# A change to a kernel

A Trainium2 kernel in raw Bass. Each change is traced through the code before it is run; then its result is given, and at the end why.

## The inputs

From the reference program:

~~~python
kernel_name = 'mk_conv_preact_d1_conv_nchw128_r4_14a504'
_drawn_inputs = setup_inputs
def setup_inputs(seed: int=0):
    np.random.seed(seed)
    _w = jnp.asarray
    def _rec_inputs():
        import jax
        import jax.numpy as jnp
        _gk = jax.random.key(seed)
        x = -0.0003957 + 1 * jax.random.normal(jax.random.fold_in(_gk, 1), (32, 32, 56, 56), jnp.float32)
        return x
    x = _rec_inputs()
    def _L0_conv_setup():
        import jax, jax.numpy as jnp
        import numpy as np
        DILATED_KS = (7, 7)
        SCALING = 1.0
        GROUPS = 1
        STRIDE = (1, 1)
        PADDING = (3, 3)
        def construct_kernel(weight, P):
            Hk, Wk = DILATED_KS
            lim_h, lim_w = (Hk // 2, Wk // 2)
            O, Cg, K = weight.shape
            ph = jnp.clip(P[0] * SCALING, -lim_h, lim_h) + lim_h
            pw = jnp.clip(P[1] * SCALING, -lim_w, lim_w) + lim_w
            ih = jnp.floor(ph).astype(jnp.int32)
            iw = jnp.floor(pw).astype(jnp.int32)
            rh = ph - ih
            rw = pw - iw
            cidx = jnp.broadcast_to(jnp.arange(Cg)[:, None], (Cg, K))
            kern = jnp.zeros((O, Cg, Hk, Wk), dtype=weight.dtype)
            corners = [(0, 0, (1 - rh) * (1 - rw)), (0, 1, (1 - rh) * rw), (1, 0, rh * (1 - rw)), (1, 1, rh * rw)]
            for di, dj, frac in corners:
                kern = kern.at[:, cidx, ih + di, iw + dj].add(weight * frac[None], mode='drop')
            return kern
        key = jax.random.key(seed)
        k1, k2, k3, k4 = jax.random.split(key, 4)
        x = jax.random.normal(k1, (32, 32, 56, 56), dtype=jnp.float32)
        weight = jax.random.normal(k2, (32, 32, 9), dtype=jnp.float32) * 0.05
        P = jax.random.normal(k3, (2, 32, 9), dtype=jnp.float32)
        bias = jax.random.normal(k4, (32,), dtype=jnp.float32) * 0.05
        return {'x': x, 'weight': weight, 'P': P, 'bias': bias}
    _L0_conv_all = _L0_conv_setup()
    _L0_conv_in = {k: v for k, v in _L0_conv_all.items() if k in ('weight', 'P', 'bias')}
    del _L0_conv_all
    return {'x': x, 'L0_conv_weight': _L0_conv_in['weight'], 'L0_conv_P': _L0_conv_in['P'], 'L0_conv_bias': _L0_conv_in['bias']}
def setup_inputs(seed=0):
    import zlib
    import numpy as np
    out = dict(_drawn_inputs(seed))
    spreads = {}
    factors = {}
    for name, (base, spread) in spreads.items():
        noise = np.random.default_rng([zlib.crc32(name.encode()), seed]).standard_normal(out[name].shape)
        drawn = base * np.exp(spread * noise) if base else spread * noise
        out[name] = jnp.asarray(drawn.astype(out[name].dtype))
    for name, factor in factors.items():
        out[name] = (out[name] * factor).astype(out[name].dtype)
    return out
~~~

## The kernel

This version passes the check below.

~~~python
import concourse.bass as bass
from concourse import mybir
from contextlib import ExitStack
BATCH, CH, SIDE = 32, 32, 56
TAPS = 7
POINTS = 9
GROUPS = 4
ROWS = SIDE // GROUPS
PER = 2
UNITS = BATCH // PER
PLANE = ROWS * SIDE
PAD = TAPS // 2
WPAD = 64
QW = SIDE // 4
QS = QW + 1
N = PER * ROWS * QW
SLOTS = ROWS + 1
XLINES = PER * SLOTS
HALF = 64
X_SCALE = 256.0
W_SCALE = 2048.0
EPS = 1e-5
RING = 4
WINDOW = (2, 1, 0, 3)
STREAMS = [(1, 1), (1, 0), (1, 2), (0, 1), (0, 0), (0, 2), (2, 1), (2, 0), (2, 2)]
NS = len(STREAMS)
BATCHES = [(0, 1), (1, 2), (3, 1), (4, 2), (6, 1), (7, 2)]
THIRDS = 3
DIFFS = 4
NORMS = 2
OUTS = 6
NEWTON = 5
DMA = 16
LOAD = PER * GROUPS * DMA
SHIFTS = GROUPS * DMA
CHUNKS = 3
CP = CH * CHUNKS
def build(nc, x, weight, P, bias, out):
    fp32 = mybir.dt.float32
    fp16 = mybir.dt.float16
    i32 = mybir.dt.int32
    ALU = mybir.AluOpType
    ACT = mybir.ActivationFunctionType
    AX = mybir.AxisListType
    ctx = ExitStack()
    with ctx:
        def sb(name, shape, dt):
            return ctx.enter_context(nc.sbuf_tensor(name, shape, dt))
        def ps(name, shape):
            return ctx.enter_context(nc.psum_tensor(name, shape, fp32))
        def sem(name):
            return ctx.enter_context(nc.semaphore(name))
        xraw = sb("xraw", [128, RING * PER, PLANE], fp32)
        junk = sb("junk", [128, 2, PER, PLANE], fp16)
        moments = sb("moments", [128, 2 * PER], fp32)
        ssq = moments[:, 0:PER]
        xsum = moments[:, PER:2 * PER]
        negmean = sb("negmean", [128, PER], fp32)
        var = sb("var", [128, PER], fp32)
        rinv = sb("rinv", [128, PER], fp32)
        rtmp = sb("rtmp", [128, PER], fp32)
        scale = sb("scale", [128, PER], fp32)
        offset = sb("offset", [128, PER], fp32)
        xn = sb("xn", [128, 2, 2, XLINES, WPAD // 2], fp32)
        d = sb("d", [128, 2, XLINES, WPAD // 2], fp32)
        e = sb("e", [128, 3, 2, XLINES, QS], fp32)
        xs = sb("xs", [128, 2, NS, 2, SLOTS, QS, PER], fp16)
        xb = sb("xb", [128, 2, NS, 2, SLOTS, QS, PER], fp16)
        eo = sb("eo", [128, N, 2], fp32)
        part = sb("part", [128, 2, N, 2], fp32)
        result = sb("result", [128, 2, PER * PLANE], fp32)
        wnat = sb("wnat", [CH, CH * POINTS], fp32)
        pts = sb("pts", [CP, 2, CHUNKS], fp32)
        offs = sb("offs", [CP, 24], fp32)
        hat = sb("hat", [CP, CHUNKS, 24], fp32)
        ident = sb("ident", [CH, CH], fp32)
        eye = sb("eye", [128, 128], fp32)
        fold = sb("fold", [128, 128], fp32)
        own = sb("own", [CP, CH], fp32)
        diag = sb("diag", [CP, CHUNKS, 16, CH], fp32)
        cols = sb("cols", [CP, CHUNKS, 8, CH], fp32)
        kern = sb("kern", [128, 4, 2, 2, HALF], fp32)
        sums4 = sb("sums4", [128, 5, 2, 2, HALF], fp32)
        w = sb("w", [128, 2, NS, 2, 2, HALF], fp16)
        wmax = sb("wmax", [CH, 1], fp32)
        srow = sb("srow", [1, 5], fp32)
        scales = sb("scales", [128, 3], fp32)
        biascol = sb("biascol", [128, 1], fp32)
        ones = sb("ones", [1, 128], fp32)
        unused = sb("unused", [1, 1], fp32)
        zeros = sb("zeros", [128, 512], fp16)
        ps_eo = ps("ps_eo", [128, 2, 512])
        ps_x = ps("ps_x", [128, 2, 512])
        ps_y = ps("ps_y", [128, 2, 512])
        ps_s = ps("ps_s", [128, 2, 512])
        STAT = 400
        var_ps = ps_eo[:, 0, STAT:STAT + PER]
        mean_ps = ps_eo[:, 0, STAT + PER:STAT + 2 * PER]
        x_loaded = [sem(f"x_loaded_{r}") for r in range(RING)]
        stored = [sem("stored_even"), sem("stored_odd")]
        weights_loaded = sem("weights_loaded")
        points_loaded = sem("points_loaded")
        bias_loaded = sem("bias_loaded")
        shifted = [[sem(f"shifted_{'even' if par == 0 else 'odd'}_{b}") for b in range(THIRDS)] for par in range(2)]
        sum_ready = sem("sum_ready")
        negmean_ready = sem("negmean_ready")
        ssq_ready = sem("ssq_ready")
        folded = sem("folded")
        var_ready = sem("var_ready")
        rinv_ready = sem("rinv_ready")
        newton = sem("newton")
        normalised = sem("normalised")
        last_group_normalised = sem("last_group_normalised")
        differenced = sem("differenced")
        hi_ready = sem("hi_ready")
        lo_ready = sem("lo_ready")
        conv_done = sem("conv_done")
        m11_passed = sem("m11_passed")
        eo_ready = sem("eo_ready")
        seeded = sem("seeded")
        combined = sem("combined")
        eye_built = sem("eye_built")
        own_built = sem("own_built")
        fold_built = sem("fold_built")
        offs_built = sem("offs_built")
        ones_built = sem("ones_built")
        ident_built = sem("ident_built")
        zeros_built = sem("zeros_built")
        xn_zeroed = sem("xn_zeroed")
        ends_zeroed = sem("ends_zeroed")
        edges_zeroed = sem("edges_zeroed")
        hats = sem("hats")
        diag_ready = sem("diag_ready")
        cols_ready = sem("cols_ready")
        weights_turned = sem("weights_turned")
        wmax_ready = sem("wmax_ready")
        wmax_row = sem("wmax_row")
        srow_step = sem("srow_step")
        scales_in_psum = sem("scales_in_psum")
        scales_ready = sem("scales_ready")
        kern_in_psum = sem("kern_in_psum")
        kern_ready = sem("kern_ready")
        filt_summed = sem("filt_summed")
        whi_ready = sem("whi_ready")
        wlo_ready = sem("wlo_ready")
        marked = sem("marked")
        block = ctx.enter_context(nc.Block())
        def image(r, m):
            return xraw[:, r * PER + m, :]
        def dram_rows(t, u, m, g):
            return t[bass.ds(u * PER + m, 1), :, GROUPS - 1 - g::GROUPS, :].rearrange("m c n w -> (m c) n w")
        def fetch(queue, u, r, m, g):
            queue.dma_start(image(r, m)[32 * g:32 * g + 32, :].rearrange("c (n w) -> c n w", w=SIDE),
                            dram_rows(x, u, m, g)).then_inc(x_loaded[r], DMA)
        def mean_fold(u):
            return 2 * u + 1
        def var_fold(u):
            return 2 * u + 2
        def put(queue, u, par, m, g):
            queue.dma_start(dram_rows(out, u, m, g),
                            result[32 * g:32 * g + 32, par, PLANE * m:PLANE * (m + 1)].rearrange(
                                "c (n w) -> c n w", w=SIDE)).then_inc(stored[par], DMA)
        def last_store(queue, first):
            queue.wait_ge(combined, OUTS * UNITS)
            for m in range(PER):
                for g in (first, first + 2):
                    put(queue, UNITS - 1, (UNITS - 1) % 2, m, g)
        def width(s):
            return QS - 1 if STREAMS[s] in ((1, 1), (1, 2), (2, 1), (2, 2)) else QS
        def stream(s, par, count):
            i, j = STREAMS[s]
            if j != 1:
                return e[:, i].rearrange("p s (m n) q -> p s m (n q)", m=PER)
            src = xn[:, par, 0] if i == 1 else d[:, i // 2]
            return src[:, :, 1:2 * width(s):2].rearrange("p (m n) q -> p m n q", m=PER)
        def halves(par, n, s, count):
            if count == 1:
                return xs[:, par, s, n, :, 0:width(s)].rearrange("p n q m -> p m n q")
            return xs[:, par, s:s + count, n].rearrange("p s n q m -> p s m (n q)")
        def both(ap, step):
            return bass.AP(tensor=ap.tensor, offset=ap.offset, ap=[ap.ap[0], [step, 2], *ap.ap[1:]])
        def bank(s):
            if s in (0, 3, 6):
                return ps_s[:, s // 6, 0:N]
            return {1: ps_eo, 4: ps_x, 7: ps_y}[s - (s % 3 == 2)][:, (s % 3) - 1, 0:N]
        def pair_of(t):
            return t[:, :, 0:N].rearrange("p k n -> p n k")
        def two_phases(flat, k):
            return flat.rearrange("p (n k) -> p n k", k=4)[:, :, k::2]
        SUMS = [((1, 2), 0, 1), ((3, 4), 3, 3)]
        PURE = [(0, 4), (1, 7)]
        def filters(n):
            if n == 0:
                return sums4[:, 4:5], slice(0, 1)
            if n == 1:
                return sums4[:, 0:2], slice(1, 3)
            if n == 2:
                return kern[:, 0::2], slice(4, 6)
            if n == 3:
                return sums4[:, 2:4], slice(3, 7, 3)
            return kern[:, 1::2], slice(7, 9)
        FILTER_STEPS = 5
        FILTER_OF = (1, 2, 2, 4, 3, 3, 4, 5, 5)
        def flat(ap):
            return ap.rearrange("p s a b c -> p s (a b c)")
        @block.sync
        def _(sp):
            def load(u, r, groups=range(GROUPS)):
                for m in range(PER):
                    for g in groups:
                        fetch(sp, u, r, m, g)
            def store(u, par):
                sp.wait_ge(combined, OUTS * u + OUTS)
                for m in range(PER):
                    for g in range(GROUPS):
                        put(sp, u, par, m, g)
            load(0, 0, (0, 1))
            load(1, 1)
            sp.dma_start(biascol[:, :], bias.rearrange("(a c b) -> a c b", a=1, b=1)
                         .broadcast_to([GROUPS, CH, 1])).then_inc(bias_loaded, DMA)
            load(2, 2)
            load(3, 3)
            with sp.Fori(0, UNITS // RING - 1) as it:
                for h in range(RING):
                    u = it * RING + h
                    sp.wait_ge(seeded, 2 * u + 2)
                    sp.wait_ge(last_group_normalised, NORMS * u + NORMS)
                    load(u + RING, h)
                    store(u, h % 2)
            for u in range(UNITS - RING, UNITS - 1):
                store(u, u % 2)
            last_store(sp, 0)
            for par in range(2):
                sp.wait_ge(stored[par], LOAD * (UNITS // 2))
        @block.scalar
        def _(act):
            for m in range(PER):
                for g in (2, 3):
                    fetch(act, 0, 0, m, g)
            act.wait_ge(ones_built, 1)
            act.activation(unused[:, :], ones[:, 0:1], ACT.Abs_reciprocal_sqrt)
            def sums(u, r, nth):
                act.wait_ge(x_loaded[r], LOAD * (nth + 1))
                if not isinstance(u, int) or u > 0:
                    act.wait_ge(folded, mean_fold(u - 1))
                for m in range(PER):
                    last = act.activation(junk[:, r % 2, m, :], image(r, m), ACT.Identity, accum_out=xsum[:, m:m + 1])
                last.then_inc(sum_ready, 1)
            def squares(u, r):
                act.wait_ge(negmean_ready, u + 1)
                if not isinstance(u, int) or u > 0:
                    act.wait_ge(folded, var_fold(u - 1))
                for m in range(PER):
                    last = act.activation(junk[:, r % 2, m, :], image(r, m), ACT.Square, bias=negmean[:, m:m + 1],
                                          accum_out=ssq[:, m:m + 1])
                last.then_inc(ssq_ready, 1)
            def root(u):
                act.wait_ge(var_ready, u + 1)
                act.activation(rinv[:, :], var[:, :], ACT.Abs_reciprocal_sqrt).then_inc(rinv_ready, 1)
            def normalise(u, r, first=False):
                act.wait_ge(newton, NEWTON * (u + 1))
                if not first:
                    act.wait_ge(differenced, DIFFS * (u - 1))
                    act.wait_ge(hi_ready, NS * (u - 1))
                    act.wait_ge(lo_ready, NS * (u - 1))
                for m in range(PER):
                    act.activation(xn[0:96, r % 2, :, SLOTS * m + 1:SLOTS * m + 1 + ROWS, 1:1 + SIDE // 2],
                                   image(r, m)[0:96, :].rearrange("p (n w k) -> p k n w", n=ROWS, k=2),
                                   ACT.Identity, bias=offset[0:96, m:m + 1],
                                   scale=scale[0:96, m:m + 1]).then_inc(normalised, 1)
            def high(u, par, s, count, first=False):
                if s == 0:
                    act.wait_ge(normalised, NORMS * (u + 1))
                    act.wait_ge(last_group_normalised, NORMS * (u + 1))
                else:
                    act.wait_ge(differenced, DIFFS * u + {1: 1, 3: 2, 4: 3, 6: 2, 7: 4}[s])
                if not first:
                    act.wait_ge(conv_done, NS * (u - 2) + s + count)
                act.activation(halves(par, 0, s, count), stream(s, par, count), ACT.Copy).then_inc(hi_ready, count)
            def middle(u, first=False):
                act.wait_ge(conv_done, NS * u + 1)
                if first:
                    act.wait_ge(marked, 3)
                else:
                    act.wait_ge(combined, OUTS * (u - 1) + 4)
                act.activation(bank(6), bank(0), ACT.Copy).then_inc(m11_passed, 1)
            def gather(u, first=False):
                act.wait_ge(conv_done, NS * u + 3)
                if not first:
                    act.wait_ge(combined, OUTS * (u - 1) + 4)
                act.activation(eo[:, :, :], pair_of(ps_eo), ACT.Identity, bias=biascol[:, 0:1],
                               scale=scales[:, 1:2]).then_inc(eo_ready, 1)
            def seed(u, r, k, first=False):
                if first:
                    act.wait_ge(marked, k + 1)
                else:
                    act.wait_ge(combined, OUTS * (u - 1) + (3, 6)[k])
                photo = xraw[:, PER * r:PER * (r + 1), :].rearrange("p m (n k) -> p m n k", k=4)[:, :, :, k::2]
                act.activation(pair_of((ps_x, ps_y)[k]).rearrange("p (n m) k -> p m n k", m=PER), photo,
                               ACT.Copy, scale=scales[:, 2:3]).then_inc(seeded, 1)
            def step(u, h, nth, nxt, stats, early, first=False, second=False):
                a = 1 - h % 2
                if nxt:
                    high(u + 1, a, *BATCHES[0], first=first)
                    high(u + 1, a, *BATCHES[1], first=first)
                middle(u, first)
                seed(u, h, 0, first)
                if stats and not first:
                    squares(u + 2, (h + 2) % RING)
                gather(u, first)
                if early and not first:
                    sums(u + 3, (h + 3) % RING, nth)
                if nxt:
                    high(u + 1, a, *BATCHES[2], first=first)
                    high(u + 1, a, *BATCHES[3], first=first)
                if first:
                    squares(2, 2)
                if nxt:
                    high(u + 1, a, *BATCHES[4], first=first)
                    high(u + 1, a, *BATCHES[5], first=first)
                if first:
                    sums(3, 3, nth)
                seed(u, h, 1, first)
                if stats:
                    root(u + 2)
                    normalise(u + 2, (h + 2) % RING)
            sums(0, 0, 0)
            squares(0, 0)
            root(0)
            act.wait_ge(xn_zeroed, 6)
            normalise(0, 0, first=True)
            def filter_high(n):
                act.wait_ge(filt_summed, (3, 1, 0, 2, 0)[n])
                act.wait_ge(kern_ready, 2)
                src, dst = filters(n)
                act.activation(flat(w[:, 0, dst]), flat(src), ACT.Copy).then_inc(whi_ready, 1)
            act.wait_ge(edges_zeroed, 2)
            high(0, 0, *BATCHES[0], first=True)
            filter_high(0)
            filter_high(1)
            high(0, 0, *BATCHES[1], first=True)
            sums(1, 1, 0)
            filter_high(2)
            filter_high(3)
            filter_high(4)
            for batch in BATCHES[2:]:
                high(0, 0, *batch, first=True)
            squares(1, 1)
            root(1)
            sums(2, 2, 0)
            normalise(1, 1, first=True)
            act.wait_ge(bias_loaded, DMA)
            for h in range(RING):
                step(h, h, (h + 3) // RING, True, True, True, first=h == 0)
            with act.Fori(1, UNITS // RING - 1) as it:
                for h in range(RING):
                    step(it * RING + h, h, it + (h + 3) // RING, True, True, True)
            for h in range(RING):
                u = UNITS - RING + h
                step(u, h, (u + 3) // RING, u + 1 < UNITS, u + 2 < UNITS, u + 3 < UNITS)
            last_store(act, 1)
        @block.vector
        def _(dve):
            def mean(u):
                dve.wait_ge(folded, mean_fold(u))
                dve.wait_ge(newton, NEWTON * u)
                dve.tensor_copy(negmean[:, :], mean_ps).then_inc(negmean_ready, 1)
            def spread(u):
                dve.wait_ge(folded, var_fold(u))
                dve.wait_ge(newton, NEWTON * u)
                dve.tensor_scalar(var[:, :], var_ps, -1.0, EPS, ALU.mult, ALU.add).then_inc(var_ready, 1)
            def less(o, x0, shift, x1):
                dve.tensor_tensor(o, both(x0, shift), both(x1, 0), ALU.subtract).then_inc(differenced, 1)
            def odd_differences(u, par):
                dve.wait_ge(normalised, NORMS * (u + 1))
                dve.wait_ge(last_group_normalised, NORMS * (u + 1))
                less(e[:, 1], xn[:, par, 0, :, 0:2 * QS:2], 2, xn[:, par, 0, :, 1:2 * QS:2])
            def differences(u, par):
                half = 2 * QS + 1
                dve.wait_ge(normalised, NORMS * (u + 1))
                dve.wait_ge(last_group_normalised, NORMS * (u + 1))
                even = xn[:, par, 1, :, 0:half]
                before = bass.AP(tensor=even.tensor, offset=even.offset - 1, ap=even.ap)
                less(d[:, :, :, 0:half], before, 1, xn[:, par, 0, :, 0:half])
            def second_differences(u, i):
                dve.wait_ge(differenced, DIFFS * u + 2)
                less(e[:, i], d[:, i // 2, :, 0:2 * QS:2], 2, d[:, i // 2, :, 1:2 * QS:2])
            def low(u, par, s, count):
                dve.wait_ge(hi_ready, NS * u + s + count)
                dve.tensor_tensor(halves(par, 1, s, count), stream(s, par, count), halves(par, 0, s, count),
                                  ALU.subtract).then_inc(lo_ready, count)
            def add(o, psum, x):
                dve.scalar_tensor_tensor(o, psum, scales[:, 1:2], x, ALU.mult, ALU.add).then_inc(combined, 1)
            def twice(ap):
                return ap.unsqueeze(2).broadcast_to([128, N, 2])
            def outs_1(u):
                dve.wait_ge(conv_done, NS * u + 4)
                dve.wait_ge(eo_ready, u + 1)
                add(part[:, 0], twice(bank(3)), eo[:, :, :])
            def outs_2(u, par, nth):
                dve.wait_ge(conv_done, NS * u + 6)
                dve.wait_ge(combined, OUTS * u + 1)
                dve.wait_ge(stored[par], LOAD * nth)
                for m in range(PER):
                    add(two_phases(result[:, par, PLANE * m:PLANE * (m + 1)], 0), pair_of(ps_x)[:, m::PER],
                        part[:, 0, m::PER])
            def outs_3(u):
                dve.wait_ge(conv_done, NS * u + 7)
                dve.wait_ge(eo_ready, u + 1)
                add(part[:, 1], twice(bank(6)), eo[:, :, :])
            def outs_4(u, par):
                dve.wait_ge(conv_done, NS * u + 9)
                dve.wait_ge(combined, OUTS * u + 4)
                for m in range(PER):
                    add(two_phases(result[:, par, PLANE * m:PLANE * (m + 1)], 1), pair_of(ps_y)[:, m::PER],
                        part[:, 1, m::PER])
            def step(u, h, nth, nxt, stats, early, first=False):
                a = 1 - h
                if nxt:
                    odd_differences(u + 1, a)
                    differences(u + 1, a)
                    low(u + 1, a, *BATCHES[0])
                    low(u + 1, a, *BATCHES[1])
                    second_differences(u + 1, 0)
                    second_differences(u + 1, 2)
                if first:
                    mean(2)
                if nxt:
                    low(u + 1, a, *BATCHES[2])
                outs_1(u)
                if stats and not first:
                    spread(u + 2)
                if nxt:
                    low(u + 1, a, *BATCHES[3])
                    low(u + 1, a, *BATCHES[4])
                outs_2(u, h, nth)
                if nxt:
                    low(u + 1, a, *BATCHES[5])
                if first:
                    spread(2)
                outs_3(u)
                if early:
                    mean(u + 3)
                outs_4(u, h)
            dve.memset(zeros[:, :], 0.0).then_inc(zeros_built, 1)
            for n in range(16):
                g, r, t = n % 4, n // 4 % 2, n // 8
                dve.memset(offs[:, n:n + 1], -float(4 * t + WINDOW[g] - 1 + r)).then_inc(offs_built, 1)
            dve.memset(ones[:, :], 1.0).then_inc(ones_built, 1)
            dve.memset(xn[:, :, :, :, 0:1], 0.0).then_inc(xn_zeroed, 1)
            dve.memset(xn[:, :, :, :, 1 + SIDE // 2:WPAD // 2], 0.0).then_inc(xn_zeroed, 1)
            for par in range(2):
                dve.memset(xn[:, par, :, ::SLOTS, 1:1 + SIDE // 2], 0.0).then_inc(xn_zeroed, 1)
                dve.memset(xn[96:128, par, :, ROWS::SLOTS, 1:1 + SIDE // 2], 0.0).then_inc(xn_zeroed, 1)
            dve.wait_ge(points_loaded, 2 * DMA)
            dve.tensor_scalar(pts[:, :, :], pts[:, :, :], -float(PAD), float(PAD), ALU.max, ALU.min).then_inc(hats, 1)
            dve.wait_ge(hats, 1)
            dve.wait_ge(offs_built, 16 + 8)
            for a, b, t in ((0, 16, 0), (16, 24, 1)):
                dve.scalar_tensor_tensor(hat[:, :, a:b], pts[:, t, :].unsqueeze(2).broadcast_to([CP, CHUNKS, b - a]),
                                         float(PAD), offs[:, a:b].unsqueeze(1).broadcast_to([CP, CHUNKS, b - a]),
                                         ALU.add, ALU.add).then_inc(hats, 1)
            dve.wait_ge(hats, 3)
            dve.scalar_tensor_tensor(hat[:, :, :], hat[:, :, :], -1.0, hat[:, :, :], ALU.mult, ALU.min
                                     ).then_inc(hats, 1)
            dve.wait_ge(hats, 4)
            dve.tensor_scalar(hat[:, :, :], hat[:, :, :], 1.0, 0.0, ALU.add, ALU.max).then_inc(hats, 1)
            dve.wait_ge(weights_loaded, DMA)
            dve.tensor_reduce(wmax[:, :], wnat[:, :], AX.X, ALU.max, apply_absolute_value=True
                              ).then_inc(wmax_ready, 1)
            dve.wait_ge(hats, 5)
            dve.wait_ge(own_built, 1 + CHUNKS)
            dve.wait_ge(weights_turned, 1)
            for k in range(CHUNKS):
                dve.tensor_tensor(diag[:, k], hat[:, k, 0:16].unsqueeze(2).broadcast_to([CP, 16, CH]),
                                  own[:, :].unsqueeze(1).broadcast_to([CP, 16, CH]), ALU.mult
                                  ).then_inc(diag_ready, 1)
                dve.tensor_tensor(cols[:, k], ps_s[0:CP, 0, CH * k:CH * k + CH].unsqueeze(1).broadcast_to([CP, 8, CH]),
                                  hat[:, k, 16:24].unsqueeze(2).broadcast_to([CP, 8, CH]), ALU.mult
                                  ).then_inc(cols_ready, 1)
            mean(0)
            dve.wait_ge(wmax_row, 1)
            dve.tensor_reduce(srow[:, 0:1], ps_s[0:1, 1, 0:CH], AX.X, ALU.max).then_inc(srow_step, 1)
            dve.wait_ge(srow_step, 1)
            dve.tensor_scalar(srow[:, 1:2], srow[:, 0:1], 2.0 ** -60, None, ALU.max).then_inc(srow_step, 1)
            dve.wait_ge(srow_step, 2)
            dve.tensor_scalar(srow[:, 0:1].bitcast(i32), srow[:, 1:2].bitcast(i32), 0x7F800000, None,
                              ALU.bitwise_and).then_inc(srow_step, 1)
            dve.wait_ge(srow_step, 3)
            dve.reciprocal(srow[:, 1:2], srow[:, 0:1]).then_inc(srow_step, 1)
            dve.wait_ge(srow_step, 4)
            dve.tensor_scalar(srow[:, 2:3], srow[:, 1:2], W_SCALE, None, ALU.mult).then_inc(srow_step, 1)
            dve.tensor_scalar(srow[:, 3:4], srow[:, 0:1], 1.0 / (W_SCALE * X_SCALE), None,
                              ALU.mult).then_inc(srow_step, 1)
            dve.tensor_scalar(srow[:, 4:5], srow[:, 1:2], W_SCALE * X_SCALE, None, ALU.mult).then_inc(srow_step, 1)
            dve.wait_ge(scales_in_psum, 1)
            dve.tensor_copy(scales[:, :], ps_s[:, 0, 128:131]).then_inc(scales_ready, 1)
            dve.wait_ge(scales_ready, 1)
            spread(0)
            for t, pair in enumerate((ps_x, ps_y)):
                dve.wait_ge(kern_in_psum, 2 * t + 2)
                dve.tensor_scalar(kern[:, :, :, t, :].rearrange("p j q (r o) -> p r (j q) o", r=2),
                                  pair[:, :, 0:256].rearrange("p r (v o) -> p r v o", o=CH),
                                  scales[:, 0:1], None, ALU.mult).then_inc(kern_ready, 1)
            def filter_sum(n, o, a, b):
                dve.tensor_tensor(flat(o), flat(a), flat(b), ALU.add).then_inc(filt_summed, 1)
            def filter_low(n):
                dve.wait_ge(whi_ready, n + 1)
                src, dst = filters(n)
                dve.tensor_tensor(flat(w[:, 1, dst]), flat(src), flat(w[:, 0, dst]), ALU.subtract
                                  ).then_inc(wlo_ready, 1)
            dve.wait_ge(kern_ready, 2)
            filter_sum(0, sums4[:, 0:2], kern[:, 0::2], kern[:, 1::2])
            filter_sum(1, sums4[:, 2:4], kern[:, 0:2], kern[:, 2:4])
            dve.wait_ge(filt_summed, 1)
            filter_sum(2, sums4[:, 4:5], sums4[:, 0:1], sums4[:, 1:2])
            odd_differences(0, 0)
            differences(0, 0)
            low(0, 0, *BATCHES[0])
            filter_low(0)
            low(0, 0, *BATCHES[1])
            filter_low(1)
            second_differences(0, 0)
            second_differences(0, 2)
            mean(1)
            for batch in BATCHES[2:4]:
                low(0, 0, *batch)
            for n in (2, 3, 4):
                filter_low(n)
            for batch in BATCHES[4:]:
                low(0, 0, *batch)
            spread(1)
            for u in range(2):
                step(u, u, 0, True, True, True, first=u == 0)
            with dve.Fori(1, UNITS // 2 - 2) as it:
                for h in range(2):
                    step(it * 2 + h, h, it, True, True, True)
            for h in range(4):
                u = UNITS - 4 + h
                step(u, u % 2, u // 2, u + 1 < UNITS, u + 2 < UNITS, u + 3 < UNITS)
        @block.gpsimd
        def _(pool):
            for t in range(2):
                pool.dma_start(pts[:, t, :], P[t:t + 1].rearrange("t c (a k) -> (t c a) k", a=CHUNKS)
                               ).then_inc(points_loaded, DMA)
            pool.dma_start(wnat[:, :], weight.rearrange("o c k -> o (c k)")).then_inc(weights_loaded, DMA)
            pool.memset(ident[:, :], 0.0).then_inc(ident_built, 1)
            pool.wait_ge(ident_built, 1)
            pool.affine_select(out=ident[:, :], in_=ident[:, :], compare_op=ALU.not_equal, fill=1.0,
                               base=0, pattern=[[-1, CH]], channel_multiplier=1).then_inc(ident_built, 1)
            for n in range(8):
                j, q = n // 2, n % 2
                pool.memset(offs[:, 16 + n:17 + n], -float(4 * q + j)).then_inc(offs_built, 1)
            pool.memset(own[:, :], 0.0).then_inc(own_built, 1)
            for n in range(CHUNKS):
                pool.wait_ge(own_built, n + 1)
                pool.affine_select(out=own[:, :], in_=own[:, :], compare_op=ALU.not_equal, fill=1.0,
                                   base=-n, pattern=[[-CHUNKS, CH]], channel_multiplier=1).then_inc(own_built, 1)
            pool.memset(eye[:, :], 0.0).then_inc(eye_built, 1)
            for n, k in enumerate(range(1 - GROUPS, GROUPS)):
                pool.wait_ge(eye_built, n + 1)
                pool.affine_select(out=eye[:, :], in_=eye[:, :], compare_op=ALU.not_equal, fill=1.0,
                                   base=32 * k, pattern=[[-1, 128]], channel_multiplier=1).then_inc(eye_built, 1)
            pool.wait_ge(eye_built, 2 * GROUPS)
            pool.tensor_scalar(fold[:, :], eye[:, :], -1.0 / (SIDE * SIDE), None, ALU.mult).then_inc(fold_built, 1)
            for par in range(2):
                pool.memset(xs[:, par, 0::6, :, :, QS - 1, :].rearrange("p s a n m -> p s (a n) m"), 0.0
                            ).then_inc(edges_zeroed, 1)
            for b in range(THIRDS):
                pool.memset(xb[:, :, 3 * b + 2, 1, SLOTS - 1], 0.0).then_inc(ends_zeroed, 1)
            def shift(u, par, b):
                pool.wait_ge(hi_ready, NS * u + 3 * b + 3)
                pool.wait_ge(lo_ready, NS * u + 3 * b + 3)
                line = QS * PER
                run = 3 * 2 * SLOTS * line
                src = xs[:, par, 3 * b:3 * b + 3].rearrange("p s a n q m -> p (s a n q m)")
                dst = xb[:, par, 3 * b:3 * b + 3].rearrange("p s a n q m -> p (s a n q m)")
                for g in (0, 2, 1, 3):
                    past, k = divmod(WINDOW[g] + 2, GROUPS)
                    f = WINDOW.index(k)
                    pool.dma_start(dst[32 * g:32 * g + 32, 0:run - line * past],
                                   src[32 * f:32 * f + 32, line * past:run]).then_inc(shifted[par][b], DMA)
            def newton_step(u):
                k = NEWTON * u
                pool.wait_ge(rinv_ready, u + 1)
                pool.tensor_tensor(rtmp[:, :], rinv[:, :], rinv[:, :], ALU.mult).then_inc(newton, 1)
                pool.wait_ge(newton, k + 1)
                pool.tensor_tensor(rtmp[:, :], rtmp[:, :], var[:, :], ALU.mult).then_inc(newton, 1)
                pool.wait_ge(newton, k + 2)
                pool.tensor_scalar(rtmp[:, :], rtmp[:, :], -0.5 * X_SCALE, 1.5 * X_SCALE,
                                   ALU.mult, ALU.add).then_inc(newton, 1)
                pool.wait_ge(newton, k + 3)
                if u:
                    pool.wait_ge(normalised, NORMS * u)
                    pool.wait_ge(last_group_normalised, NORMS * u)
                pool.tensor_tensor(scale[:, :], rtmp[:, :], rinv[:, :], ALU.mult).then_inc(newton, 1)
                pool.wait_ge(newton, k + 4)
                pool.wait_ge(negmean_ready, u + 1)
                pool.tensor_tensor(offset[:, :], scale[:, :], negmean[:, :], ALU.mult).then_inc(newton, 1)
            def normalise(u):
                newton_step(u)
                pool.wait_ge(newton, NEWTON * (u + 1))
                if u > 1:
                    pool.wait_ge(differenced, DIFFS * (u - 1))
                    pool.wait_ge(hi_ready, NS * (u - 1))
                    pool.wait_ge(lo_ready, NS * (u - 1))
                for m in range(PER):
                    pool.tensor_scalar(xn[96:128, u % 2, :, SLOTS * m:SLOTS * m + ROWS, 1:1 + SIDE // 2],
                                       image(u % RING, m)[96:128, :].rearrange("p (n w k) -> p k n w", n=ROWS, k=2),
                                       scale[96:128, m:m + 1], offset[96:128, m:m + 1], ALU.mult, ALU.add
                                       ).then_inc(last_group_normalised, 1)
            pool.wait_ge(ends_zeroed, THIRDS)
            pool.wait_ge(xn_zeroed, 6)
            normalise(0)
            for u in range(UNITS):
                shift(u, u % 2, 0)
                if u == 0:
                    shift(u, u % 2, 1)
                if u + 1 < UNITS:
                    normalise(u + 1)
                if u:
                    shift(u, u % 2, 1)
                shift(u, u % 2, 2)
        @block.tensor
        def _(pe):
            pe.wait_ge(zeros_built, 1)
            for n in range(8):
                pe.matmul(ps_y[:, n % 2, 0:N], zeros[:, 0:128], zeros[:, 0:N], start=True, stop=True)
            pe.wait_ge(weights_loaded, DMA)
            pe.wait_ge(ident_built, 2)
            by_point = wnat[:, :].rearrange("o (p k) -> o k p", k=CHUNKS)
            for k in range(CHUNKS):
                last = pe.matmul(ps_s[0:CP, 0, CH * k:CH * k + CH], by_point[:, k], ident[:, :], start=True, stop=True)
            last.then_inc(weights_turned, 1)
            pe.wait_ge(wmax_ready, 1)
            pe.matmul(ps_s[0:1, 1, 0:CH], wmax[:, :], ident[:, :], start=True, stop=True).then_inc(wmax_row, 1)
            def fold_columns(a, b):
                for p in (0, HALF):
                    last = pe.matmul(ps_eo[p:p + HALF, 0, STAT + a:STAT + b], fold[:, p:p + HALF], moments[:, a:b],
                                     start=True, stop=True)
                last.then_inc(folded, 1)
            def mean(u):
                pe.wait_ge(sum_ready, u + 1)
                pe.wait_ge(negmean_ready, u)
                if not isinstance(u, int) or u:
                    pe.wait_ge(var_ready, u)
                fold_columns(PER, 2 * PER)
            def variance(u):
                pe.wait_ge(ssq_ready, u + 1)
                pe.wait_ge(var_ready, u)
                fold_columns(0, PER)
            pe.wait_ge(ones_built, 1)
            for k in range(CHUNKS):
                pe.wait_ge(diag_ready, k + 1)
                pe.wait_ge(cols_ready, k + 1)
                if k == CHUNKS - 1:
                    pe.wait_ge(fold_built, 1)
                    pe.wait_ge(wmax_ready, 1)
                    mean(0)
                for n in range(4):
                    last = pe.matmul((ps_x, ps_y)[n // 2][:, n % 2, 0:256],
                                     diag[:, k, 4 * n:4 * n + 4, :].rearrange("p g c -> p (g c)"),
                                     cols[:, k].rearrange("p v o -> p (v o)"), start=k == 0, stop=k == CHUNKS - 1)
                    if k == CHUNKS - 1:
                        last.then_inc(kern_in_psum, 1)
            pe.wait_ge(srow_step, 7)
            pe.matmul(ps_s[:, 0, 128:131], ones[:, :], srow[:, 2:5], start=True, stop=True).then_inc(scales_in_psum, 1)
            variance(0)
            pe.wait_ge(kern_ready, 2)
            pe.wait_ge(scales_ready, 1)
            for t in (ps_x, ps_y):
                for k in range(2):
                    last = pe.matmul(t[:, k, 0:N], zeros[:, 0:128], zeros[:, 0:N], start=True, stop=True)
                last.then_inc(marked, 1)
            pe.wait_ge(srow_step, 1)
            pe.matmul(ps_s[:, 1, 0:N], zeros[:, 0:128], zeros[:, 0:N], start=True, stop=True).then_inc(marked, 1)
            mean(1)
            variance(1)
            def convolve(u, par, s, nth):
                i, j = STREAMS[s]
                pe.wait_ge(whi_ready, FILTER_OF[s])
                pe.wait_ge(lo_ready, NS * u + s + 1)
                into = bank(s).rearrange("p (n q) -> p n q", n=ROWS)
                order = [(n, q, t) for n in range(3) for q in range(2 if s < NS - 1 else 1) for t in range(2)]
                fresh = s < 3
                for c, (n, q, t) in enumerate(order):
                    if n == 2 and order[c - 1][0] == 1:
                        pe.wait_ge(wlo_ready, FILTER_OF[s])
                    wide = min(QW, width(s) - q)
                    for p, xs_or_xb in ((HALF, xs), (0, xb)):
                        if c == 0 and p == 0 and s % 3 == 0:
                            pe.wait_ge(shifted[par][s // 3], SHIFTS * (nth + 1))
                        moving = xs_or_xb[:, par, s, n % 2, t:t + ROWS, q:q + wide, :]
                        last = pe.matmul(into[p:p + HALF, :, 0:PER * wide], w[:, n // 2, s, q, t, :],
                                         moving.rearrange("p n q m -> p n (q m)"),
                                         start=fresh and c == 0, stop=c == len(order) - 1,
                                         skip_group_check=not fresh)
                last.then_inc(conv_done, 1)
            def step(u, par, nth, stats, early, first=False):
                for s in range(NS):
                    if s == 0 and not first:
                        pe.wait_ge(combined, OUTS * (u - 1) + 1)
                    if s == 1:
                        if not first:
                            pe.wait_ge(eo_ready, u)
                        pe.wait_ge(var_ready, u + 2 if stats else UNITS)
                        pe.wait_ge(negmean_ready, 2 if first else u + 3 if early else UNITS)
                    if s == 3:
                        pe.wait_ge(m11_passed, u + 1)
                    if s == 4 and first:
                        pe.wait_ge(eo_ready, 1)
                        mean(2)
                    if s == (7 if first else 5) and stats:
                        pe.wait_ge(eo_ready, u + 1)
                        variance(u + 2)
                    if s == (8 if first else 7) and early:
                        mean(u + 3)
                    if s == 4:
                        pe.wait_ge(seeded, 2 * u + 1)
                    if s == 7:
                        pe.wait_ge(seeded, 2 * u + 2)
                    convolve(u, par, s, nth)
            for u in range(2):
                step(u, u, 0, True, True, first=u == 0)
            with pe.Fori(1, UNITS // 2 - 2) as it:
                for h in range(2):
                    step(it * 2 + h, h, it, True, True)
            for h in range(4):
                u = UNITS - 4 + h
                step(u, u % 2, u // 2, u + 2 < UNITS, u + 3 < UNITS)
def kernel(**inputs):
    import numpy as np
    import concourse.bacc as bacc
    from concourse.bass_utils import run_bass_kernel_spmd
    nc = bacc.Bacc("TRN2", target_bir_lowering=False, num_devices=1)
    arrays, args = {}, []
    for name in ("x", "L0_conv_weight", "L0_conv_P", "L0_conv_bias"):
        a = np.ascontiguousarray(inputs[name])
        arrays[name] = a
        args.append(nc.dram_tensor(name, a.shape, mybir.dt.from_np(a.dtype), kind="ExternalInput").ap())
    args.append(nc.dram_tensor("out", (BATCH, CH, SIDE, SIDE), mybir.dt.float32, kind="ExternalOutput").ap())
    build(nc, *args)
    r = run_bass_kernel_spmd(nc, [arrays], core_ids=[0])
    return r.results[0]["out"]
~~~

## The check

Each version is built for the chip and then run in the instruction-level simulator with its race detector on. The run must end, and the outputs must be finite and agree with the reference within bounds. A version can fail by a data race, a semaphore race, a deadlock, NaN or inf, wrong values, a read of memory that it has not written, or a refusal by the build. The simulator fills memory that was never written with NaN and refuses most reads of bytes that still belong to an earlier tile.

## Change 1, to the kernel above

~~~diff
--- before.py
+++ after.py
@@ -317,12 +317,16 @@
                     squares(2, 2)
                 if nxt:
                     high(u + 1, a, *BATCHES[4], first=first)
+                if stats and not first:
+                    root(u + 2)
+                if nxt:
                     high(u + 1, a, *BATCHES[5], first=first)
                 if first:
                     sums(3, 3, nth)
                 seed(u, h, 1, first)
                 if stats:
-                    root(u + 2)
+                    if first:
+                        root(2)
                     normalise(u + 2, (h + 2) % RING)
             sums(0, 0, 0)
             squares(0, 0)
@@ -379,6 +383,8 @@
                 half = 2 * QS + 1
                 dve.wait_ge(normalised, NORMS * (u + 1))
                 dve.wait_ge(last_group_normalised, NORMS * (u + 1))
+                if not isinstance(u, int) or u:
+                    dve.wait_ge(lo_ready, NS * u)
                 even = xn[:, par, 1, :, 0:half]
                 before = bass.AP(tensor=even.tensor, offset=even.offset - 1, ap=even.ap)
                 less(d[:, :, :, 0:half], before, 1, xn[:, par, 0, :, 0:half])
@@ -419,6 +425,9 @@
                 if nxt:
                     odd_differences(u + 1, a)
                     differences(u + 1, a)
+                if not isinstance(u, int) or u:
+                    outs_4(u - 1, a)
+                if nxt:
                     low(u + 1, a, *BATCHES[0])
                     low(u + 1, a, *BATCHES[1])
                     second_differences(u + 1, 0)
@@ -441,7 +450,6 @@
                 outs_3(u)
                 if early:
                     mean(u + 3)
-                outs_4(u, h)
             dve.memset(zeros[:, :], 0.0).then_inc(zeros_built, 1)
             for n in range(16):
                 g, r, t = n % 4, n // 4 % 2, n // 8
@@ -538,6 +546,7 @@
             for h in range(4):
                 u = UNITS - 4 + h
                 step(u, u % 2, u // 2, u + 1 < UNITS, u + 2 < UNITS, u + 3 < UNITS)
+            outs_4(UNITS - 1, 1)
         @block.gpsimd
         def _(pool):
             for t in range(2):
~~~

### Trace

1. Hunks in order.
- ACT `step`: outside the first step, `root(u + 2)` moves from after `seed(u, h, 1)` to between high batches 4 and 5. It touches `var`, `rinv`, `var_ready` and `rinv_ready`. In the first step `root(2)` stays put.
- `differences(u)` gains `dve.wait_ge(lo_ready, NS * u)` for nonzero u.
- DVE `step(u)` runs `outs_4(u - 1, a)` after the differences of u+1. It touches `part[:, 1]`, `ps_y`, `result` and `combined`.
- The closing `outs_4(u, h)` is removed.
- `outs_4(UNITS - 1, 1)` follows the last step.

2. Trips and parity. Python steps cover u=0,1; `Fori(1, 6)` covers 2..11; the tail covers 12..15. Step 0 skips outs_4. Step 1 has h=1, a=0 and handles unit 0. Step 2 has a=1 and handles unit 1. Step 15 has a=0 and handles 14, and the final call handles 15 with parity 1. Every unit is handled once. In a Fori, u is not an int, so the guard is true.

3. Do counts on `combined` change meaning? Step u issues outs_4(u-1), reaching 6u, before outs_1(u) reaches 6u+1. The order 1; 2,3; 4; 5,6 per unit is intact. Waits at 6(u-1)+1, +3, +4 and +6 still name outs_1, outs_2, outs_3 and outs_4. `last_store` wants 96, reached by the final call.

4. Can DVE block before outs_4(u-1)? At u=2 it waits for `normalised` 8 and `last_group_normalised` 8, meaning unit 3. ACT normalises unit 3 at the end of step 1, after `seed(1, 1)`, which wants combined 6; outs_4(0) supplies that in DVE step 1. Pool normalises unit 3 in its iteration 2, after shift(2,0), which needs hi/lo 21; DVE step 1 produces those lows. Outs_4(1) wants conv_done 18, whose seed 4 comes from ACT step 1 and whose third shift comes from Pool iteration 1. No link leads back to outs_4(1). At u=1, unit 2 is normalised after `seed(0, 1)`, which waits only on `marked` 2.

5. Can the mean at the end of DVE step u block? `mean(u + 3)` wants newton 5(u+3), hence root(u+2) in ACT step u and Pool iteration u+1. That Pool part needs lows 0..2 of unit u+1, issued earlier in the same DVE step. It also needs x of u+3, loaded by sync iteration u-1 after store(u-2); that store needs outs_4(u-2), from DVE step u-1. The load precedes store(u-1). For u=0 the load is in the preamble.

6. Is the earlier root a cycle or an overwrite? At u=2 `root(4)` waits for var_ready 5, from `spread(4)` in DVE step 2. Ahead of that spread DVE needs hi batches 0..2 and conv_done 22. PE variance(4) at s=5 needs seeded 5, ssq_ready 5 and eo_ready 3, all from ACT instructions before batch 4. Nothing needs batch 5 or seed(2,1). `spread(4)` also waits for newton 20, so Pool has finished its reads of `rinv` for unit 3 before root rewrites it. The next spread waits for newton 25, protecting `var`. Pool's early rewrite of `scale` waits for both normalised counts.

7. With outs_4 gone from the step end, are d and e safe to overwrite? `d` is rewritten by differences(u+1), now behind lo_ready 9(u+1), every low of unit u; for unit 1 that is 9, met in the prologue. `e[:, 2]`, read by batch 5, is rewritten by a later second difference behind that same wait. `e[:, 1]` is rewritten before the new wait, but its reader was batch 1; afterwards outs_2(u-1) waited for outs_1(u-1), issued behind that read. VectorE is strict FIFO, though the Trainium skill ("VectorE: DVE Perf Modes") warns that this alone does not secure a read-after-write; here the hazard is a write after read with a semaphore wait between. ACT's reads are covered because each low waited for hi_ready.

8. Do part, result and PSUM hold? Outs_4 waits for combined 6(u-1)+4, so `part[:, 1]` has landed. Outs_3(u) rewrites it after outs_2(u) has waited for 6u+1. Outs_2(u-1) already waited for `stored[par]`, and outs_2(u) needs store(u-2), whose outs_4 ran in step u-1. The `ps_y` reads now run beside PE convolving unit u. The Trainium skill ("PSUM — Partial Sum Buffer") makes overlap on a bank and quadrant an error, but PE enters ps_y only at s=7 after seeded 2u+2, and that seed waits for combined 6u. Earlier streams use ps_s, ps_eo and ps_x.

9. Did later DVE work rely on the removed conv wait? Low(u+1) rewrites `xs` last read by unit u-1; its hi_ready comes from an ACT high that waited for conv_done 9(u-1)+s+count, and outs_4(u-1) now also precedes it. At the tail, step 14 still has nxt true, step 15 runs only outs, and root(15) occurs in ACT step 13. No operand form is new.

10. Weighing: no fault was found. The riskiest access is the delayed read of `ps_y` beside the next unit's convolution, closed by the seed's wait at `OUTS * (u - 1) + 6` and PE's wait at `seeded, 2 * u + 2`. The forecast is that the version passes.

Verdict before the run: it passes the check (chance of passing: 93 in 100).

### Result

The version passed the check. It also gave the right result on a Trainium2 chip.

## Why change 1 passed

A near version deadlocked:

~~~text
DeadlockException: Deadlock detected!
simulate(): machine quiescent with 5 timeline(s) still parked — deadlock:
  Core 0: ACT waits for DVE, DVE waits for ACT.
  The program has branches, so an instruction said to be still to come may never run.
  Core 0: ACT is stuck at I-607 (EventSemaphore, just before kernel.py:279): differenced (Sem124) is 6 and must be >= 7. DVE I-1429 (TensorTensor, kernel.py:377) would add 1, but comes 15 instructions after I-1407, where DVE is stuck; 25 more instructions would add to it.
[cut]
~~~

From that version to this one:

~~~diff
--- before.py
+++ after.py
@@ -428,4 +428,5 @@
                 if not isinstance(u, int) or u:
                     outs_4(u - 1, a)
+                if nxt:
                     low(u + 1, a, *BATCHES[0])
                     low(u + 1, a, *BATCHES[1])
~~~

The easiest place to break is `step(0)` on VectorE. The moved `outs_4(u - 1, a)` must be skipped there, but the work below it must still run. The second `if nxt:` ends the guard `if not isinstance(u, int) or u:`, so low batches 0 and 1 of unit 1 and both `second_differences` still run when u=0.

The near version lacked that line, leaving them under the u guard. Unit 0 raises `differenced` to 4. In step 0 only `odd_differences(1, 1)` and `differences(1, 1)` follow, giving 6. ACT's `high` for batch (4, 2) of unit 1 waits for `DIFFS * u + 3` = 7, which is the message's "is 6 must be >= 7". DVE is likely parked at `low` for that same batch, which wants `hi_ready` 15 while ACT has reached 13; the message names no wait for DVE. The missing adds would come only from later DVE instructions. The rule comes from the code and message: a count waited for must be reached without passing the waiter.

The move itself is held by waits in the code. PE enters `ps_y` at s=7 after `seeded` 2u+2, and that seed waits for `combined` 6u. The call `outs_4(UNITS - 1, 1)` brings `combined` to 96 for the last stores.

The trace in hindsight. The forecast was right. Steps 2 to 5 and 8 carried it: each unit's outs_4 runs once, no wait leads back to it, and `ps_y` is protected by the seed. The trace did not test what the second `if nxt:` does at u=0; step 4 takes the lows of later units as issued, and step 9 looks at nxt only in the tail. The simulator pass settles the cycle questions of steps 4 to 6 there and shows no race in the delayed reads. The separate chip run gave the right result.

To carry over. When a guarded call is inserted in the middle of a guarded group in an unrolled pipeline step, check at the first and last trips which guard the remaining instructions fall under, and recount the semaphores that they feed.
